# A change to a kernel

A Trainium2 kernel in raw Bass. Each change is traced through the code before it is run; then its result is given, and at the end why.

## The inputs

The reference program's inputs, by name, type and shape:

~~~text
x: float32 [3125, 64]
src: int32 [103125]
dst: int32 [103125]
edge_attr_64: float32 [103125, 64]
L0_gnn_enc_node_w: float32 [64, 64]
L0_gnn_enc_node_b: float32 [64]
L0_gnn_enc_edge_w: float32 [64, 64]
L0_gnn_enc_edge_b: float32 [64]
L0_gnn_ln_g: float32 [4, 64]
L0_gnn_ln_b: float32 [4, 64]
L0_gnn_mlp1_w: float32 [4, 64, 128]
L0_gnn_mlp1_b: float32 [4, 128]
L0_gnn_mlp_ln_g: float32 [4, 128]
L0_gnn_mlp_ln_b: float32 [4, 128]
L0_gnn_mlp2_w: float32 [4, 128, 64]
L0_gnn_mlp2_b: float32 [4, 64]
L0_gnn_t: float32 [4]
~~~

## The kernel

This version passes the check below. Parts that the changes do not touch are left out, as marked.

~~~python
import concourse.bass as bass
from concourse import mybir
from contextlib import ExitStack
P = 128
F = 64
HID = 128
LAYERS = 4
NODES = 3125
EDGES = 103125
NT = -(-NODES // P)
NP_ROWS = NT * P
HALVES = 2
CH = 1024
KT = CH // P
BANK = 512
SLOTS = 3
XS = 4
SQ = 32
NSQ = CH // SQ
FB = F // SQ
NSTORE = P // SQ
EA = -(-EDGES // HALVES)
EB = EDGES - EA
COLS = -(-EA // BANK) * BANK
NBLK = -(-COLS // CH)
TAIL = [512, 512, 256, 128, 128]
WIDTHS = [CH] * ((COLS - sum(TAIL)) // CH) + TAIL
STARTS = [sum(WIDTHS[:_c]) for _c in range(len(WIDTHS))]
NCH = len(WIDTHS)
ROWS = P // HALVES
RC = COLS // ROWS
SKIP = (COLS - EA) // P
BOUNDARY_ROW = NBLK * CH * HALVES
ZERO_ROW = BOUNDARY_ROW + 1
TABLE_ROWS = BOUNDARY_ROW + 2
EPS_MSG = 1e-7
LN_EPS = 1e-5
BIG = 1.5e38
FAR = 1 << 20
GROUPS = [(0, 3), (3, 4), (7, 4), (11, 4), (15, 4), (19, 4), (23, 2)]
NG = len(GROUPS)
TG = 4
H0_GROUPS = [(0, 7), (7, 7), (14, 7), (21, 4)]
KEY_SLOTS = 3
KEEP_CHUNKS = 2
KEEP_SLOTS = 2
NKEEP = -(-NCH // KEEP_CHUNKS)
GB = 5
PIECES_1H = NT // GB
SPLIT = 2
PARTS = [(0, SPLIT), (SPLIT, PIECES_1H)]
CHOSEN = [c for c in range(NCH) if c % 2 == 0 and 4 <= c <= 48]
NB1H = len(CHOSEN)
EARLY = NB1H
PART_SCALE = [2.0 ** 14, 2.0 ** 13, 2.0 ** 11, 2.0 ** 7, 2.0 ** -1]
BANK_COLS = HALVES * BANK
SUB = NB1H * BANK_COLS // P
assert ROWS * RC == COLS and sum(n for _, n in GROUPS) == NT and sum(n for _, n in H0_GROUPS) == NT
def width(c):
    return WIDTHS[c]
def tiles(c):
    return width(c) // P
def first_tile(c):
    return SKIP if c == 0 else 0
def one_hot_bank(layer, c):
    n = CHOSEN.index(c) if c in CHOSEN else None
    return None if layer == 0 and n is not None and n >= EARLY else n
def built_in(layer, n):
    return layer == (0 if n < EARLY else 1)
def banks_before(layer, n):
    return n if layer == 0 else EARLY + (layer - 1) * NB1H + n
def loads_before(layer, n):
    return n if layer == 1 else EARLY + (layer - 2) * NB1H + n
def gathered_tiles(layer, c):
    return tiles(c) if one_hot_bank(layer, c) is None else BANK // P
def part_of(i):
    return 0 if i < SPLIT else 1
def block_of(c):
    return STARTS[c] // CH, STARTS[c] % CH
def keep_chunks(b):
    return range(b * KEEP_CHUNKS, min((b + 1) * KEEP_CHUNKS, NCH))
GATHERS_UP_TO = []
for _g in range(LAYERS * NCH):
    _c = _g % NCH
    GATHERS_UP_TO.append((GATHERS_UP_TO[_g - SLOTS] if _g >= SLOTS else 0) + HALVES * (gathered_tiles(_g // NCH, _c) - first_tile(_c)))
assert sum(WIDTHS) == COLS and NCH % SLOTS == 0 and NCH % 2 == 0 and NT % GB == 0 and SUB * P == NB1H * BANK_COLS
assert all(tiles(c) == KT and c >= 3 for c in CHOSEN)
def gnn_kernel(nc, x_nodes, x_t, dst_stream, src_tiles, src_banks, attr_t, enc_node_w, enc_node_b, enc_edge_w, enc_edge_b,
               ln_g, ln_b, mlp1, mlp_ln_g, mlp_ln_b, mlp2_w, mlp2_b, t_in,
               z_table, rows_table, keep_dram, keys_dram, bits_dram, one_hot_dram, out):
    f32, i32, u8 = mybir.dt.float32, mybir.dt.int32, mybir.dt.uint8
    bf16, fp8 = mybir.dt.bfloat16, mybir.dt.float8e5
    ALU, ACT, AX = mybir.AluOpType, mybir.ActivationFunctionType, mybir.AxisListType
# ... lines 94 to 98 left out
    with ExitStack() as ctx:
        def sb(name, shape, dt=f32):
            return ctx.enter_context(nc.sbuf_tensor(name, shape, dt))
        def slots(name, n, shape, dt=f32):
            return [sb(f"{name}{s}", shape, dt) for s in range(n)]
        def sem(name):
            return ctx.enter_context(nc.semaphore(name))
        def sems(name, n):
            return [sem(f"{name}{s}") for s in range(n)]
# ... lines 108 to 126 left out
        one_hot = sb("one_hot", [P, PIECES_1H, GB, BANK_COLS], fp8)
# ... lines 128 to 150 left out
        x_sb = sb("x_sb", [P, NT, F])
        z_sb = sb("z_sb", [P, NT, F])
        h_sb = sb("h_sb", [P, NT, F])
        agg = sb("agg", [P, NT, 2 * F])
        shared = sb("shared", [P, 4 * TG * HID + 4 * TG * F])
        def carve(at, n, inner):
            return shared[:, at:at + TG * inner * n].rearrange("p (s t e) -> p s t e", s=n, e=inner)
        hid_all, nb_all = carve(0, 2, HID), carve(4 * TG * HID, 2, F)
        hid, nb = [hid_all[:, s] for s in range(2)], [nb_all[:, s] for s in range(2)]
        hidT = [shared[:, (2 + s) * TG * HID:(3 + s) * TG * HID] for s in range(2)]
        z_rest = shared[:, 0:NT * F].rearrange("p (t f) -> p t f", f=F)
        BW = BANK_COLS // 4
        bits_now = [shared[:, 0:(PIECES_1H + 1) * BW], sb("bits_odd", [P, (PIECES_1H + 1) * BW])[:, :]]
        bits_words = [b.bitcast(i32) for b in bits_now]
        lane_bytes = [b[:, PIECES_1H * BW:(PIECES_1H + 1) * BW].bitcast(u8) for b in bits_now]
        lane_bits = shared[:, (PIECES_1H + 1) * BW:(PIECES_1H + 1 + GB) * BW].bitcast(i32)
        lane_miss = shared[:, (PIECES_1H + 1 + GB) * BW:(PIECES_1H + 2 + GB) * BW].bitcast(u8)
        node_in = slots("node_in", 2, [P, TG, F])
        inT = slots("inT", 2, [F + 1, TG * P])
# ... lines 170 to 174 left out
        var1, sd1, rstd1 = (slots(n, 2, [P, TG]) for n in ("var1", "sd1", "rstd1"))
        var2, sd2, rstd2 = (slots(n, 2, [P, TG]) for n in ("var2", "sd2", "rstd2"))
        var3, sd3, rstd3, mean3 = (slots(n, 2, [P, TG]) for n in ("var3", "sd3", "rstd3", "mean3"))
        agg_parts = agg[:, :, :].rearrange("p t (f q j) -> p t f q j", q=2, j=SQ)
        agg_flat = agg[:, :, :].rearrange("p t e -> p (t e)")
        keys = agg_flat[:, 0:RC]
        key_rows = [agg_flat[:, (1 + i) % KEY_SLOTS * RC:((1 + i) % KEY_SLOTS + 1) * RC] for i in range(KEY_SLOTS)]
        dnow = msg[0][:, 0:RC].bitcast(i32)
# ... lines 183 to 210 left out
        X = [ctx.enter_context(nc.psum_tensor(f"X{s}", [P, CH], f32)) for s in range(XS)]
# ... lines 212 to 215 left out
        def ends_at(layer):
            return X[(layer + 1) * NCH % XS][0:1, :]
# ... lines 218 to 220 left out
        params_landed, t_landed, idx_landed, nodes_landed = sem("params_landed"), sem("t_landed"), sem("idx_landed"), sem("nodes_landed")
        pool_set, ident_set, zero_stored = sem("pool_set"), sem("ident_set"), sem("zero_stored")
        keep_ready, keep_stored, keep_landed = sem("keep_ready"), sem("keep_stored"), sems("keep_landed", KEEP_SLOTS)
        banks_landed, bits_steps, bits_ready, bits_stored = sem("banks_landed"), sem("bits_steps"), sem("bits_ready"), sem("bits_stored")
        bits_landed, off_lane, spread, built = sems("bits_landed", 2), sem("off_lane"), sem("spread"), sem("built")
        used, hot_stored, hot_landed = sem("used"), sems("hot_stored", len(PARTS)), sems("hot_landed", len(PARTS))
        split_steps, z_split, attr_used = sem("split_steps"), sem("z_split"), sem("attr_used")
        keys_stored, prep = sem("keys_stored"), sem("prep")
        diag_ready, bounds_ready, h0_ready, h0_copied = sem("diag_ready"), sem("bounds_ready"), sem("h0_ready"), sem("h0_copied")
# ... lines 230 to 250 left out
        N_X, N_DST, N_CONST, N_PARAM = 3, 6, 3, 7
        PREP_CHUNKS = range(1, 1 + NT)
        @block.sync
        def _(sp):
# ... lines 255 to 266 left out
            def load_attr(g):
                if g >= SLOTS:
                    sp.wait_ge(attr_used, g - SLOTS + 1)
                c = g % NCH
                blk, at = block_of(c)
                sp.dma_start(attr[g % SLOTS][:, 0:width(c)], attr_t[blk * P:(blk + 1) * P, at:at + width(c)])\
                    .then_inc(attr_landed[g % SLOTS], 16)
# ... lines 274 to 283 left out
            def store_rows(layer, c, parts):
                g = layer * NCH + c
                blk, at = block_of(c)
                b0 = at // SQ
                n = NSQ - b0 if layer == 0 and c == NCH - 1 else width(c) // SQ
                sp.wait_ge(rows_ready, g + 1)
                for a in parts:
                    sp.dma_start(rows_by_chunk[blk, a, :, b0:b0 + n, :],
                                 rows[g % 2][a * SQ:(a + 1) * SQ, 0:n].rearrange("i b q j -> i b (q j)")).then_inc(stored[g % 2], 16)
            def load_bits(n):
                if n == 0:
                    sp.wait_ge(bits_stored, 16)
                    sp.wait_ge(z_split, 1)
                if n >= 2:
                    sp.wait_ge(built, (n - 1) * PIECES_1H)
                if n >= EARLY:
                    sp.wait_ge(z_split, 2)
                sp.dma_start(bits_now[n % 2].bitcast(u8).rearrange("p (r c) -> p r c", c=BANK_COLS),
                             bits_dram[:, n * BANK_COLS:(n + 1) * BANK_COLS].unsqueeze(0)
                             .broadcast_to([P, PIECES_1H + 1, BANK_COLS])).then_inc(bits_landed[n % 2], 16)
            def store_part(n, part):
                a, b = PARTS[part]
                sp.wait_ge(built, n * PIECES_1H + b)
                sp.dma_start(one_hot_dram[n * P:(n + 1) * P, a:b], one_hot[:, a:b]).then_inc(hot_stored[part], 16)
            load_attr(0)
            sp.wait_ge(consts_set, 4)
# ... lines 310 to 327 left out
            sp.wait_ge(bits_ready, 1)
            sp.dma_start(bits_dram.rearrange("r (q c) -> q r c", c=SUB), bits).then_inc(bits_stored, 16)
            load_bits(0)
            load_bits(1)
# ... lines 332 to 335 left out
            sp.dma_start(b1c[:, :], mlp_ln_b).then_inc(params_landed, 16)
            sp.dma_start(lng[:, :, :], ln_g.broadcast_to([P, LAYERS, F])).then_inc(params_landed, 16)
            sp.dma_start(lnb[:, :, :], ln_b.broadcast_to([P, LAYERS, F])).then_inc(params_landed, 16)
            sp.dma_start(x_sb[:, :, :], x_nodes).then_inc(nodes_landed, 16)
            sp.dma_start(rows_table[ZERO_ROW:ZERO_ROW + 1, :], zero_row[:, :]).then_inc(zero_stored, 16)
            loaded = 3
            for layer in range(LAYERS):
                for c in range(NCH):
# ... lines 344 to 346 left out
                    while loaded <= min(g + SLOTS + 2, (layer + 1) * NCH + SLOTS - 1, LAYERS * NCH - 1):
                        load_attr(loaded)
                        loaded += 1
                    if layer == 1 and c == 0:
                        for n in range(EARLY, min(EARLY + 2, NB1H)):
                            load_bits(n)
                    if layer < 2:
                        for part in range(len(PARTS)):
                            n = one_hot_bank(layer, c + 2 + (part == 0))
                            if n is not None and built_in(layer, n):
                                store_part(n, part)
                        n = one_hot_bank(layer, c + 2)
                        if n is not None and built_in(layer, n) and n + 2 < (EARLY if layer == 0 else NB1H):
                            load_bits(n + 2)
                    store_rows(layer, c, range(NSTORE if c < NCH - 1 else NSTORE // 2))
                sp.wait_ge(ends_ready, layer + 1)
                sp.dma_start(rows_table[BOUNDARY_ROW:BOUNDARY_ROW + 1, :],
                             ends_row[:, :, :, :].rearrange("o f q j -> o (f q j)")).then_inc(ends_stored, 16)
# ... lines 365 to 388 left out
            def settle():
                pool.sem_inc(settled, 1)
# ... lines 391 to 432 left out
        def _(pe):
# ... lines 434 to 445 left out
            def edge_product(layer, c):
                g = layer * NCH + c
                s = g % SLOTS
                pe.wait_ge(attr_landed[s], 16 * (g // SLOTS + 1))
                if g >= XS:
                    pe.wait_ge(num_ready, g - XS + 1)
                for b in range(0, width(c), BANK):
                    last = nc.tensor.matmul(X[g % XS][:, b:b + BANK], enc_edge2[:, :], attr[s][:, b:b + BANK],
                                            start=True, stop=False)
                last.then_inc(attr_used, 1)
            def add_by_one_hot(layer, c, part):
                x = X[(layer * NCH + c) % XS]
                n = one_hot_bank(layer, c)
                if part == 0 and n == 0:
                    pe.wait_ge(z_split, layer + 1)
                if not built_in(layer, n):
                    pe.wait_ge(hot_landed[part], 16 * (loads_before(layer, n) + 1))
                for i in range(*PARTS[part]):
                    if built_in(layer, n):
                        pe.wait_ge(built, n * PIECES_1H + i + 1)
                    for k in range(GB):
                        for third in range(3):
                            for h in range(HALVES):
                                last = nc.tensor.matmul(x[h * F:(h + 1) * F, BANK:CH], z_parts[:, i * GB + k, third, :],
                                                        one_hot[:, i, k, h * BANK:(h + 1) * BANK], start=False,
                                                        stop=(i * GB + k == NT - 1 and third == 2))
                    last.then_inc(used, 1)
            def add_rows(layer, c):
                g = layer * NCH + c
                s = g % SLOTS
                pe.wait_ge(gathered[s], 16 * GATHERS_UP_TO[g])
                for k in range(gathered_tiles(layer, c)):
                    last = nc.tensor.matmul(X[g % XS][:, k * P:(k + 1) * P], gath[s][:, k * P:(k + 1) * P], ident[:, :],
                                            is_transpose=True, start=False,
                                            stop=((k + 1) * P % BANK == 0 or k + 1 == tiles(c)))
                last.then_inc(x_ready, 1)
            def turn_z(q, i, n):
                if q >= 2:
                    pe.wait_ge(in_copied, q - 1)
                for k in range(n):
                    nc.tensor.matmul(in_bank[q % 2][0:F, k * P:(k + 1) * P], z_sb[:, GROUPS[i][0] + k, :], ident[:, :],
                                     is_transpose=True, start=k == 0, stop=False)
            def turn_in(q, n):
                pe.wait_ge(in_ready, q + 1)
                for k in range(n):
                    last = nc.tensor.matmul(in_bank[q % 2][0:F, k * P:(k + 1) * P], node_in[q % 2][:, k, :], ident[:, :],
                                            is_transpose=True, start=False, stop=k == n - 1)
                last.then_inc(in_t, 1)
            def hidden(q, i, n, layer):
                pe.wait_ge(in_copied, q + 1)
                for k in range(n):
                    last = nc.tensor.matmul(hid_bank[q % 2][:, k * HID:(k + 1) * HID], inT[q % 2][:, k * P:(k + 1) * P],
                                            w1[:, layer, :], start=True, stop=True)
                last.then_inc(hidden_ready, 1)
            def turn_hid(q, i, n):
                pe.wait_ge(hid_ready, q + 1)
                for k in range(n):
                    last = nc.tensor.transpose(turn_bank[q % 2][:, k * P:(k + 1) * P], hid[q % 2][:, k, :], ident[:, :])
                last.then_inc(hid_t, 1)
            def convolve(q, i, n, layer):
                pe.wait_ge(hid_copied, q + 1)
                for k in range(n):
                    last = nc.tensor.matmul(conv_bank[q % 2][:, k * F:(k + 1) * F], hidT[q % 2][:, k * P:(k + 1) * P],
                                            w2[:, layer, :], start=True, stop=True)
                last.then_inc(conv_ready, 1)
            for layer in range(LAYERS):
                if layer > 0:
                    pe.wait_ge(h_added, layer * NG)
                edge_product(layer, 0)
                edge_product(layer, 1)
                for c in range(NCH):
                    add_rows(layer, c)
                    if c + 2 < NCH:
                        edge_product(layer, c + 2)
                    if one_hot_bank(layer, c + 1) is not None:
                        add_by_one_hot(layer, c + 1, 1)
                    if one_hot_bank(layer, c + 2) is not None:
                        add_by_one_hot(layer, c + 2, 0)
                g = layer * NCH + NCH - 1
                w = width(NCH - 1)
                pe.wait_ge(last_max, g + 1)
                pe.wait_ge(num_ready, g - XS + 2)
                nc.tensor.matmul(ends_at(layer)[:, 0:P], top[g % 2][:, :], ident[:, :], start=True, stop=True).then_inc(ends_t, 1)
                pe.wait_ge(num_ready, g + 1)
                for n in range(2):
                    last = nc.tensor.matmul(ends_at(layer)[:, (n + 1) * P:(n + 2) * P], state[g % 2][:, n, w - 1:w], ident[:, :],
                                            start=True, stop=True)
                last.then_inc(ends_t, 1)
                pe.wait_ge(ends_ready, layer + 1)
                if layer == 0:
                    pe.wait_ge(weights_ready, 1)
# ... lines 537 to 550 left out
        def _(act):
            def penalties(layer, c):
                g = layer * NCH + c
                s = g % SLOTS
                w = width(c)
                k, at = layer * NKEEP + c // KEEP_CHUNKS, STARTS[c] - STARTS[c - c % KEEP_CHUNKS]
                act.wait_ge(keep_landed[k % KEEP_SLOTS], 16 * HALVES * (k // KEEP_SLOTS + 1))
                if g >= SLOTS:
                    act.wait_ge(num_ready, g - SLOTS + 1)
                nc.scalar.activation(decay[s][:, 0:w], keep8[k % KEEP_SLOTS][:, at:at + w], ACT.Copy,
                                     scale=BIG, bias=-BIG).then_inc(pen_ready, 1)
            def messages(layer, c):
                g = layer * NCH + c
                s = g % SLOTS
                w = width(c)
                act.wait_ge(x_ready, g + 1)
                if g >= SLOTS:
                    act.wait_ge(weighted, g - SLOTS + 1)
                nc.scalar.activation(msg[s][:, 0:w], X[g % XS][:, 0:w], ACT.Relu, bias=edge_bias[:, :]).then_inc(msg_ready, 1)
                act.wait_ge(msg_ready, g + 1)
                nc.scalar.activation(X[g % XS][:, 0:w], msg[s][:, 0:w], ACT.Copy, scale=tcol[:, layer:layer + 1])\
                    .then_inc(tm_ready, 1)
            def exponents(layer, c):
                g = layer * NCH + c
                s = g % SLOTS
                w = width(c)
                x, r = X[g % XS][:, 0:w], decay[s][:, 0:w]
                act.wait_ge(last_max, g + 1)
                act.wait_ge(shifted, g + 1)
                nc.scalar.activation(r, x, ACT.Relu).then_inc(above_ready, 1)
                nc.scalar.activation(x, x, ACT.Relu, scale=-1.0).then_inc(below_ready, 1)
                act.wait_ge(above_ready, g + 1)
                nc.scalar.activation(r, r, ACT.Exp, scale=-1.0).then_inc(decay_ready, 1)
                act.wait_ge(below_ready, g + 1)
                nc.scalar.activation(x, x, ACT.Exp, scale=-1.0).then_inc(exp_ready, 1)
            def spread_lanes(n, ks):
                if ks[0] == 0:
                    act.wait_ge(bits_landed[n % 2], 16 * (n // 2 + 1))
                    if n > 0:
                        act.wait_ge(spread, GB * n)
                    nc.scalar.activation(lane_miss, lane_bytes[n % 2], ACT.Abs, bias=lane_off[:, :]).then_inc(off_lane, 1)
                    act.wait_ge(off_lane, n + 1)
                    if n > 0:
                        act.wait_ge(built, n * PIECES_1H)
                for k in ks:
                    nc.scalar.activation(lane_bits[:, k * BW:(k + 1) * BW].bitcast(u8), lane_miss, ACT.Relu,
                                         bias=bit_value[:, k:k + 1], scale=-float(4 << k)).then_inc(spread, 1)
            def count_keys(i):
                if i == 0:
                    act.wait_ge(rows_found, 1)
                act.wait_ge(keys_gathered[i % KEY_SLOTS], 16 * (i // KEY_SLOTS + 1))
                if i > 0:
                    act.wait_ge(keys_counted, i)
                nc.scalar.activation(junk[:, :], key_rows[i % KEY_SLOTS], ACT.Sign, scale=-1.0, bias=query_under[:, i:i + 1],
                                     accum_out=cnt_eq[:, i:i + 1]).then_inc(counted_under, 1)
                act.wait_ge(counted_under, i + 1)
                nc.scalar.activation(junk[:, :], key_rows[i % KEY_SLOTS], ACT.Sign, scale=-1.0, bias=query_over[:, i:i + 1],
                                     accum_out=cnt_le[:, i:i + 1]).then_inc(keys_counted, 1)
            def load_part(layer, n, part):
                a, b = PARTS[part]
                act.wait_ge(used, (banks_before(layer, n) - 1) * PIECES_1H + b)
                if layer <= 2:
                    act.wait_ge(hot_stored[part], 16 * (EARLY if layer == 1 else NB1H))
                act.dma_start(one_hot[:, a:b].bitcast(f32), one_hot_dram[n * P:(n + 1) * P, a:b].bitcast(f32)).then_inc(hot_landed[part], 16)
            def denominators(layer, i):
                t, n = GROUPS[i]
                act.wait_ge(agg_gathered[i], 16 * n * (layer + 1))
                nc.scalar.activation(nb[(layer * NG + i) % 2][:, 0:n, :].rearrange("p t (f j) -> p t f j", f=FB),
                                     agg_parts[:, t:t + n, :, 0, :], ACT.Copy, bias=1e-16)\
                    .then_inc(nb_ready, 1)
            def copy_in(q, n):
                act.wait_ge(in_t, q + 1)
                nc.scalar.activation(inT[q % 2][0:F, 0:n * P], in_bank[q % 2][0:F, 0:n * P], ACT.Copy).then_inc(in_copied, 1)
            def square_hidden(q, n):
                act.wait_ge(hidden_ready, q + 1)
                for k in range(n):
                    last = nc.scalar.activation(sq1[q % 2][:, k, :], hid_bank[q % 2][:, k * HID:(k + 1) * HID], ACT.Square,
                                                accum_out=var1[q % 2][:, k:k + 1])
                last.then_inc(var1_ready, 1)
            def deviation(count, ready, var, sd, n, scale, done):
                act.wait_ge(ready, count)
                nc.scalar.activation(sd[:, 0:n], var[:, 0:n], ACT.Sqrt, bias=eps_col[:, :], scale=scale).then_inc(done, 1)
            def copy_hid(q, n, layer):
                act.wait_ge(hid_t, q + 1)
                nc.scalar.activation(hidT[q % 2][:, 0:n * P], turn_bank[q % 2][:, 0:n * P], ACT.Relu,
                                     bias=b1c[:, layer:layer + 1], scale=g1c[:, layer:layer + 1]).then_inc(hid_copied, 1)
            def square_y(i, n):
                act.wait_ge(y_ready, i + 1)
                for k in range(n):
                    last = nc.scalar.activation(sq3[i % 2][:, k, :], yn[i % 2][:, k, :], ACT.Square, accum_out=var3[i % 2][:, k:k + 1])
                last.then_inc(var3_ready, 1)
            def write_out(i, t, n):
                act.wait_ge(rstd3_ready, i + 1)
                for k in range(n):
                    last = nc.scalar.activation(x_sb[:, t + k, :], yn[i % 2][:, k, :], ACT.Copy, scale=rstd3[i % 2][:, k:k + 1])
                last.then_inc(fin_ready, 1)
# ... lines 647 to 652 left out
            for layer in range(LAYERS):
                for c in range(NCH):
                    if c == 0:
                        penalties(layer, 0)
                        if layer == 0:
                            act.wait_ge(t_landed, 16)
                    messages(layer, c)
                    n = one_hot_bank(layer, c + 3)
                    building = n is not None and built_in(layer, n)
                    if building:
                        spread_lanes(n, range(0, 2))
                    exponents(layer, c)
# ... lines 665 to 667 left out
                        penalties(layer, c + 1)
                    if layer == 0 and c in PREP_CHUNKS:
                        count_keys(c - PREP_CHUNKS[0])
                    if layer > 0:
                        for part in range(len(PARTS)):
                            n = -1 if c == 0 else one_hot_bank(layer, c + 2 - part)
                            if n is not None and n + 1 < NB1H and not built_in(layer, n + 1):
                                load_part(layer, n + 1, part)
                act.wait_ge(ends_shifted, layer + 1)
                nc.scalar.activation(ends_exp[:, :], ends_shift[:, :], ACT.Exp).then_inc(ends_exped, 1)
                g, c = layer * NCH + NCH - 1, NCH - 1
# ... lines 679 to 682 left out
                for a in range(NSTORE // 2, NSTORE):
                    act.dma_start(rows_by_chunk[blk, a, :, b0:b0 + n, :],
                                  rows[g % 2][a * SQ:(a + 1) * SQ, 0:n].rearrange("i b q j -> i b (q j)")).then_inc(stored[g % 2], 16)
                nc.scalar.activation(sd3[0][:, 0:1], eps_col[:, :], ACT.Sqrt)
                if layer == 0:
# ... lines 688 to 709 left out
        def _(dve):
            v = nc.vector
            class Steps:
                def __init__(self, s, n=0):
                    self.s, self.n = s, n
                def mark(self, ins):
                    self.n += 1
                    ins.then_inc(self.s, 1)
                def wait(self):
                    dve.wait_ge(self.s, self.n)
                def link(self, ins):
                    self.mark(ins)
                    self.wait()
# ... lines 723 to 765 left out
            def turn_state(layer, c, q, done):
                g = layer * NCH + c
                w = width(c)
                v.transpose(rows[g % 2][:, 0:w // SQ, q, :], state[g % 2][:, q, 0:w].rearrange("p (b j) -> p b j", j=SQ))\
                    .then_inc(done, 1)
# ... lines 771 to 816 left out
            def softmax_sums(layer, c):
                running_max(layer, c)
                if c == NCH - 1:
                    ends_maxima(layer)
                if c > 0:
                    numerator_sums(layer, c - 1)
                denominator_sums(layer, c)
                if c == NCH - 1:
                    numerator_sums(layer, c)
            def split_z(layer):
                if layer == 0:
                    dve.wait_ge(h0_copied, len(H0_GROUPS))
                    dve.wait_ge(prep, p.n)
                else:
                    dve.wait_ge(z_ready, layer * NG)
                d = Steps(split_steps, layer * 4)
                d.link(v.tensor_tensor(z_rest, z_sb[:, :, :], scale_of[:, :].unsqueeze(2).broadcast_to([P, NT, F]), ALU.mult))
                d.link(v.tensor_copy(z_parts[:, :, 0, :], z_rest))
                d.link(v.tensor_tensor(z_rest, z_rest, z_parts[:, :, 0, :], ALU.subtract))
                d.link(v.tensor_copy(z_parts[:, :, 1, :], z_rest))
                v.tensor_tensor(z_parts[:, :, 2, :], z_rest, z_parts[:, :, 1, :], ALU.subtract).then_inc(z_split, 1)
# ... lines 838 to 856 left out
                        d.link(ins)
                    else:
                        ins.then_inc(bits_ready, 1)
            def build_part(layer, n, part):
                a, b = PARTS[part]
                if part == 0:
                    dve.wait_ge(bits_landed[n % 2], 16 * (n // 2 + 1))
                    dve.wait_ge(spread, GB * (n + 1))
                if n > 0:
                    dve.wait_ge(used, (banks_before(layer, n) - 1) * PIECES_1H + b)
                    dve.wait_ge(hot_stored[part], 16 * n)
                for i in range(a, b):
                    v.tensor_tensor(one_hot[:, i].rearrange("p k c -> p (k c)").bitcast(i32).rearrange("p (k c) -> p k c", k=GB),
                                    lane_bits.rearrange("p (k c) -> p k c", k=GB),
                                    bits_words[n % 2][:, i * BW:(i + 1) * BW].unsqueeze(1).broadcast_to([P, GB, BW]), ALU.bitwise_and)\
                        .then_inc(built, 1)
            def find_positions():
                dve.wait_ge(keys_counted, NT)
                dve.wait_ge(rows_found, 1)
                p.link(v.tensor_tensor(cnt_eq[:, :], cnt_le[:, :], cnt_eq[:, :], ALU.subtract))
                p.mark(v.tensor_scalar(cnt_eq[:, :], cnt_eq[:, :], 1.0, None, ALU.min))
                p.mark(v.tensor_scalar(cnt_le[:, :], cnt_le[:, :], 0.5, 0.5 * RC, ALU.mult, ALU.add))
                p.mark(v.tensor_scalar(in_b[:, :], row_f[:, :], float(ROWS), None, ALU.is_ge))
                p.link(v.tensor_scalar(pos_f[:, :], row_f[:, :], float(RC), -1.0, ALU.mult, ALU.add))
                p.link(v.tensor_tensor(pos_f[:, :], pos_f[:, :], cnt_le[:, :], ALU.add))
                p.link(v.scalar_tensor_tensor(out=pos_f[:, :], in0=in_b[:, :], scalar=float(-COLS), in1=pos_f[:, :],
                                              op0=ALU.mult, op1=ALU.add))
                p.link(v.scalar_tensor_tensor(out=pos_f[:, :], in0=pos_f[:, :], scalar=float(HALVES), in1=in_b[:, :],
                                              op0=ALU.mult, op1=ALU.add))
                p.link(v.tensor_scalar(to_end[:, :], pos_f[:, :], -1.0, float(BOUNDARY_ROW), ALU.mult, ALU.add))
                p.link(v.tensor_tensor(to_end[:, :], to_end[:, :], at_end[:, :], ALU.mult))
                p.link(v.tensor_tensor(pos_f[:, :], pos_f[:, :], to_end[:, :], ALU.add))
                p.link(v.tensor_scalar(pos_f[:, :], pos_f[:, :], float(-ZERO_ROW), None, ALU.add))
                p.link(v.tensor_tensor(pos_f[:, :], pos_f[:, :], cnt_eq[:, :], ALU.mult))
                p.link(v.tensor_scalar(pos_f[:, :], pos_f[:, :], float(ZERO_ROW), None, ALU.add))
                v.tensor_copy(pos_i[:, :], pos_f[:, :]).then_inc(pos_ready, 1)
            def centre_weights():
                dve.wait_ge(params_landed, 16 * N_PARAM)
                m = Steps(centred)
                m.mark(v.tensor_reduce(out=w1_mean[:, :], in_=w1[:, :, :], op=ALU.add, axis=AX.X))
                m.mark(v.tensor_reduce(out=w2_mean[:, :], in_=w2[:, :, :], op=ALU.add, axis=AX.X))
                m.link(v.tensor_reduce(out=b2_mean[:, :], in_=b2[:, :, :], op=ALU.add, axis=AX.X))
                m.mark(v.tensor_scalar(lnb_minus[:, :, :], lnb[:, :, :], -1.0, None, ALU.mult))
                m.mark(v.tensor_scalar(w1_mean[:, :], w1_mean[:, :], 1.0 / HID, None, ALU.mult))
                m.mark(v.tensor_scalar(w2_mean[:, :], w2_mean[:, :], 1.0 / F, None, ALU.mult))
                m.link(v.tensor_scalar(b2_mean[:, :], b2_mean[:, :], 1.0 / F, None, ALU.mult))
                m.mark(v.tensor_tensor(w1[:, :, :], w1[:, :, :], w1_mean[:, :].unsqueeze(2).broadcast_to([F + 1, LAYERS, HID]),
                                       ALU.subtract))
                m.mark(v.tensor_tensor(w2[:, :, :], w2[:, :, :], w2_mean[:, :].unsqueeze(2).broadcast_to([HID, LAYERS, F]),
                                       ALU.subtract))
                m.link(v.tensor_tensor(b2[:, :, :], b2[:, :, :], b2_mean[:, :].unsqueeze(2).broadcast_to([P, LAYERS, F]),
                                       ALU.subtract))
                m.link(v.tensor_copy(h_sb[:, :, :], b2[:, 0:1, :].broadcast_to([P, NT, F])))
                v.memset(junk[:, 0:1], 0.0).then_inc(weights_ready, 1)
# ... lines 911 to 927 left out
            def root(count, ready, sd, rstd, n):
                dve.wait_ge(ready, count)
                ns.link(v.reciprocal(rstd[:, 0:n], sd[:, 0:n]))
            def scaled(dst, src, rstd, n, size):
                return v.tensor_tensor(dst, src, rstd[:, 0:n].unsqueeze(2).broadcast_to([P, n, size]), ALU.mult)
# ... lines 933 to 996 left out
            for layer in range(LAYERS):
                split_z(layer)
                for c in range(NCH):
                    softmax_sums(layer, c)
                    n = one_hot_bank(layer, c + 3)
                    if n is not None and built_in(layer, n):
                        build_part(layer, n, 0)
                    n = one_hot_bank(layer, c + 2)
                    if n is not None and built_in(layer, n):
                        build_part(layer, n, 1)
                    if layer == 0:
                        if c == PREP_CHUNKS[-1] + 1:
                            find_positions()
                            centre_weights()
                    elif c == 0:
# ... lines 1012 to 1016 left out
def kernel(x, src, dst, edge_attr_64, L0_gnn_enc_node_w, L0_gnn_enc_node_b, L0_gnn_enc_edge_w, L0_gnn_enc_edge_b,
# ... lines 1018 to 1022 left out
    def arr(a):
        return np.asarray(a)
    x, src, dst, attr = arr(x), arr(src), arr(dst), arr(edge_attr_64)
    x_pad = np.zeros((NP_ROWS, F), x.dtype)
    x_pad[:NODES] = x
    def streams(a, front):
        s = np.zeros((HALVES, front + COLS) + a.shape[1:], a.dtype)
        s[0, front + COLS - EA:] = a[:EA]
        s[1, front + COLS - EB:] = a[EA:][::-1]
        return s
    def chunked(a):
        s = np.zeros((HALVES, NBLK * CH) + a.shape[2:], a.dtype)
        s[:, :COLS] = a
        return s.reshape((HALVES, NBLK) + ((CH,) if a.ndim > 2 else (KT, P)) + a.shape[2:])
    dst_s = streams(dst, 1)
    dst_s[0, :1 + COLS - EA] = -1
    dst_s[1, :1 + COLS - EB] = FAR
    dst_s[0, 0], dst_s[1, 0] = -2, 2 * FAR
    src_s = chunked(streams(src, 0)).transpose(3, 1, 2, 0).reshape(P, NBLK * KT * HALVES)
    src_b = np.stack([streams(src, 0)[:, c * CH + BANK:(c + 1) * CH] for c in CHOSEN]).reshape(P, SUB)
    attr_s = chunked(streams(attr, 0)).transpose(1, 0, 3, 2).reshape(NBLK * P, CH)
    nxt = list(range(1, LAYERS)) + [0]
    mlp1 = np.concatenate([arr(L0_gnn_mlp1_w), arr(L0_gnn_mlp1_b)[:, None, :]], axis=1)
# ... lines 1046 to 1067 left out
    args = [nc.dram_tensor(k, a.shape, mybir.dt.from_np(a.dtype), kind="ExternalInput").ap() for k, a in arrays.items()]
    f32 = mybir.dt.float32
    args.append(nc.dram_tensor("z_table", (NP_ROWS, F), f32).ap())
    args.append(nc.dram_tensor("rows_table", (TABLE_ROWS, 2 * F), f32).ap())
    args.append(nc.dram_tensor("keep_dram", (HALVES, COLS), mybir.dt.uint8).ap())
    args.append(nc.dram_tensor("keys_dram", (P, RC), f32).ap())
    args.append(nc.dram_tensor("bits_dram", (PIECES_1H + 1, NB1H * BANK_COLS), mybir.dt.uint8).ap())
    args.append(nc.dram_tensor("one_hot_dram", (NB1H * P, PIECES_1H, GB, BANK_COLS), mybir.dt.float8e5).ap())
    args.append(nc.dram_tensor("y_out", (NODES, F), f32, kind="ExternalOutput").ap())
# ... lines 1077 to 1080 left out
~~~

## The check

Each version is built for the chip and then run in the instruction-level simulator with its race detector on. The run must end, and the outputs must be finite and agree with the reference within bounds. A version can fail by a data race, a semaphore race, a deadlock, NaN or inf, wrong values, a read of memory that it has not written, or a refusal by the build. The simulator fills memory that was never written with NaN and refuses most reads of bytes that still belong to an earlier tile.

## Change 1, to the kernel above

~~~diff
--- before.py
+++ after.py
@@ -49,9 +49,11 @@
 PIECES_1H = NT // GB
 SPLIT = 2
 PARTS = [(0, SPLIT), (SPLIT, PIECES_1H)]
-CHOSEN = [c for c in range(NCH) if c % 2 == 0 and 4 <= c <= 48]
-NB1H = len(CHOSEN)
-EARLY = NB1H
+HOT_SLOTS = 2
+FIRST_CHOSEN = [c for c in range(NCH) if c % 2 == 0 and 4 <= c <= 48]
+CHOSEN = [c for c in range(NCH) if (c % 2 == 0 or c % 8 == 5) and 4 <= c <= 48]
+BANKS = sorted(set(FIRST_CHOSEN + CHOSEN))
+NB1H = len(BANKS)
 PART_SCALE = [2.0 ** 14, 2.0 ** 13, 2.0 ** 11, 2.0 ** 7, 2.0 ** -1]
 BANK_COLS = HALVES * BANK
 SUB = NB1H * BANK_COLS // P
@@ -62,19 +64,20 @@
     return width(c) // P
 def first_tile(c):
     return SKIP if c == 0 else 0
-def one_hot_bank(layer, c):
-    n = CHOSEN.index(c) if c in CHOSEN else None
-    return None if layer == 0 and n is not None and n >= EARLY else n
-def built_in(layer, n):
-    return layer == (0 if n < EARLY else 1)
-def banks_before(layer, n):
-    return n if layer == 0 else EARLY + (layer - 1) * NB1H + n
-def loads_before(layer, n):
-    return n if layer == 1 else EARLY + (layer - 2) * NB1H + n
+def chosen(layer):
+    return FIRST_CHOSEN if layer == 0 else CHOSEN
+def bank_of(c):
+    return BANKS.index(c) if c in BANKS else None
+def pieces_before(layer, c):
+    past = len(FIRST_CHOSEN) + (layer - 1) * len(CHOSEN) if layer > 0 else 0
+    return PIECES_1H * (past + sum(k < c for k in chosen(layer)))
+def hot_slot(c):
+    return CHOSEN.index(c) % HOT_SLOTS
+def loads_before(layer, c):
+    per_layer = sum(hot_slot(k) == hot_slot(c) for k in CHOSEN)
+    return (layer - 1) * per_layer + CHOSEN.index(c) // HOT_SLOTS
 def gathered_tiles(layer, c):
-    return tiles(c) if one_hot_bank(layer, c) is None else BANK // P
-def part_of(i):
-    return 0 if i < SPLIT else 1
+    return BANK // P if c in chosen(layer) else tiles(c)
 def block_of(c):
     return STARTS[c] // CH, STARTS[c] % CH
 def keep_chunks(b):
@@ -84,7 +87,7 @@
     _c = _g % NCH
     GATHERS_UP_TO.append((GATHERS_UP_TO[_g - SLOTS] if _g >= SLOTS else 0) + HALVES * (gathered_tiles(_g // NCH, _c) - first_tile(_c)))
 assert sum(WIDTHS) == COLS and NCH % SLOTS == 0 and NCH % 2 == 0 and NT % GB == 0 and SUB * P == NB1H * BANK_COLS
-assert all(tiles(c) == KT and c >= 3 for c in CHOSEN)
+assert all(tiles(c) == KT and c >= 4 for c in BANKS)
 def gnn_kernel(nc, x_nodes, x_t, dst_stream, src_tiles, src_banks, attr_t, enc_node_w, enc_node_b, enc_edge_w, enc_edge_b,
                ln_g, ln_b, mlp1, mlp_ln_g, mlp_ln_b, mlp2_w, mlp2_b, t_in,
                z_table, rows_table, keep_dram, keys_dram, bits_dram, one_hot_dram, out):
@@ -151,19 +154,24 @@
         x_sb = sb("x_sb", [P, NT, F])
         z_sb = sb("z_sb", [P, NT, F])
         h_sb = sb("h_sb", [P, NT, F])
-        agg = sb("agg", [P, NT, 2 * F])
-        shared = sb("shared", [P, 4 * TG * HID + 4 * TG * F])
+        BW = BANK_COLS // 4
+        HOT_WORDS = PIECES_1H * GB * BANK_COLS // 4
+        N_SHARED, N_AGG, N_BITS = 4 * TG * HID + 4 * TG * F, NT * 2 * F, (PIECES_1H + 1) * BW
+        between = sb("between", [P, N_SHARED + N_AGG + N_BITS])
+        shared = between[:, 0:N_SHARED]
+        agg = between[:, N_SHARED:N_SHARED + N_AGG].rearrange("p (t e) -> p t e", e=2 * F)
+        hot = [one_hot, between[:, 0:HOT_WORDS].bitcast(fp8).rearrange("p (i k c) -> p i k c", i=PIECES_1H, k=GB)]
         def carve(at, n, inner):
             return shared[:, at:at + TG * inner * n].rearrange("p (s t e) -> p s t e", s=n, e=inner)
         hid_all, nb_all = carve(0, 2, HID), carve(4 * TG * HID, 2, F)
         hid, nb = [hid_all[:, s] for s in range(2)], [nb_all[:, s] for s in range(2)]
         hidT = [shared[:, (2 + s) * TG * HID:(3 + s) * TG * HID] for s in range(2)]
         z_rest = shared[:, 0:NT * F].rearrange("p (t f) -> p t f", f=F)
-        BW = BANK_COLS // 4
-        bits_now = [shared[:, 0:(PIECES_1H + 1) * BW], sb("bits_odd", [P, (PIECES_1H + 1) * BW])[:, :]]
+        bits_now = [shared[:, 0:N_BITS], between[:, N_SHARED + N_AGG:N_SHARED + N_AGG + N_BITS]]
         bits_words = [b.bitcast(i32) for b in bits_now]
         lane_bytes = [b[:, PIECES_1H * BW:(PIECES_1H + 1) * BW].bitcast(u8) for b in bits_now]
-        lane_bits = shared[:, (PIECES_1H + 1) * BW:(PIECES_1H + 1 + GB) * BW].bitcast(i32)
+        lane_bits = [shared[:, (PIECES_1H + 1) * BW:(PIECES_1H + 1 + GB) * BW].bitcast(i32),
+                     x_sb[:, :, :].rearrange("p t f -> p (t f)")[:, 0:GB * BW].bitcast(i32)]
         lane_miss = shared[:, (PIECES_1H + 1 + GB) * BW:(PIECES_1H + 2 + GB) * BW].bitcast(u8)
         node_in = slots("node_in", 2, [P, TG, F])
         inT = slots("inT", 2, [F + 1, TG * P])
@@ -175,8 +183,8 @@
         var1, sd1, rstd1 = (slots(n, 2, [P, TG]) for n in ("var1", "sd1", "rstd1"))
         var2, sd2, rstd2 = (slots(n, 2, [P, TG]) for n in ("var2", "sd2", "rstd2"))
         var3, sd3, rstd3, mean3 = (slots(n, 2, [P, TG]) for n in ("var3", "sd3", "rstd3", "mean3"))
-        agg_parts = agg[:, :, :].rearrange("p t (f q j) -> p t f q j", q=2, j=SQ)
-        agg_flat = agg[:, :, :].rearrange("p t e -> p (t e)")
+        agg_parts = agg.rearrange("p t (f q j) -> p t f q j", q=2, j=SQ)
+        agg_flat = between[:, N_SHARED:N_SHARED + N_AGG]
         keys = agg_flat[:, 0:RC]
         key_rows = [agg_flat[:, (1 + i) % KEY_SLOTS * RC:((1 + i) % KEY_SLOTS + 1) * RC] for i in range(KEY_SLOTS)]
         dnow = msg[0][:, 0:RC].bitcast(i32)
@@ -223,7 +231,7 @@
         keep_ready, keep_stored, keep_landed = sem("keep_ready"), sem("keep_stored"), sems("keep_landed", KEEP_SLOTS)
         banks_landed, bits_steps, bits_ready, bits_stored = sem("banks_landed"), sem("bits_steps"), sem("bits_ready"), sem("bits_stored")
         bits_landed, off_lane, spread, built = sems("bits_landed", 2), sem("off_lane"), sem("spread"), sem("built")
-        used, hot_stored, hot_landed = sem("used"), sems("hot_stored", len(PARTS)), sems("hot_landed", len(PARTS))
+        used, hot_stored, hot_landed = sem("used"), sems("hot_stored", len(PARTS)), [sems(f"hot_landed{s}_", len(PARTS)) for s in range(HOT_SLOTS)]
         split_steps, z_split, attr_used = sem("split_steps"), sem("z_split"), sem("attr_used")
         keys_stored, prep = sem("keys_stored"), sem("prep")
         diag_ready, bounds_ready, h0_ready, h0_copied = sem("diag_ready"), sem("bounds_ready"), sem("h0_ready"), sem("h0_copied")
@@ -296,8 +304,6 @@
                     sp.wait_ge(z_split, 1)
                 if n >= 2:
                     sp.wait_ge(built, (n - 1) * PIECES_1H)
-                if n >= EARLY:
-                    sp.wait_ge(z_split, 2)
                 sp.dma_start(bits_now[n % 2].bitcast(u8).rearrange("p (r c) -> p r c", c=BANK_COLS),
                              bits_dram[:, n * BANK_COLS:(n + 1) * BANK_COLS].unsqueeze(0)
                              .broadcast_to([P, PIECES_1H + 1, BANK_COLS])).then_inc(bits_landed[n % 2], 16)
@@ -336,7 +342,6 @@
             sp.dma_start(b1c[:, :], mlp_ln_b).then_inc(params_landed, 16)
             sp.dma_start(lng[:, :, :], ln_g.broadcast_to([P, LAYERS, F])).then_inc(params_landed, 16)
             sp.dma_start(lnb[:, :, :], ln_b.broadcast_to([P, LAYERS, F])).then_inc(params_landed, 16)
-            sp.dma_start(x_sb[:, :, :], x_nodes).then_inc(nodes_landed, 16)
             sp.dma_start(rows_table[ZERO_ROW:ZERO_ROW + 1, :], zero_row[:, :]).then_inc(zero_stored, 16)
             loaded = 3
             for layer in range(LAYERS):
@@ -347,17 +352,17 @@
                     while loaded <= min(g + SLOTS + 2, (layer + 1) * NCH + SLOTS - 1, LAYERS * NCH - 1):
                         load_attr(loaded)
                         loaded += 1
-                    if layer == 1 and c == 0:
-                        for n in range(EARLY, min(EARLY + 2, NB1H)):
-                            load_bits(n)
-                    if layer < 2:
+                    if layer == 0:
                         for part in range(len(PARTS)):
-                            n = one_hot_bank(layer, c + 2 + (part == 0))
-                            if n is not None and built_in(layer, n):
+                            n = bank_of(c + 2 + (part == 0))
+                            if n is not None:
                                 store_part(n, part)
-                        n = one_hot_bank(layer, c + 2)
-                        if n is not None and built_in(layer, n) and n + 2 < (EARLY if layer == 0 else NB1H):
+                        n = bank_of(c + 2)
+                        if n is not None and n + 2 < NB1H:
                             load_bits(n + 2)
+                    if layer == LAYERS - 1 and c == 0:
+                        sp.wait_ge(built, NB1H * PIECES_1H)
+                        sp.dma_start(x_sb[:, :, :], x_nodes).then_inc(nodes_landed, 16)
                     store_rows(layer, c, range(NSTORE if c < NCH - 1 else NSTORE // 2))
                 sp.wait_ge(ends_ready, layer + 1)
                 sp.dma_start(rows_table[BOUNDARY_ROW:BOUNDARY_ROW + 1, :],
@@ -455,19 +460,21 @@
                 last.then_inc(attr_used, 1)
             def add_by_one_hot(layer, c, part):
                 x = X[(layer * NCH + c) % XS]
-                n = one_hot_bank(layer, c)
-                if part == 0 and n == 0:
+                if part == 0 and c == chosen(layer)[0]:
                     pe.wait_ge(z_split, layer + 1)
-                if not built_in(layer, n):
-                    pe.wait_ge(hot_landed[part], 16 * (loads_before(layer, n) + 1))
+                if layer == 0:
+                    bank = one_hot
+                else:
+                    bank = hot[hot_slot(c)]
+                    pe.wait_ge(hot_landed[hot_slot(c)][part], 16 * (loads_before(layer, c) + 1))
                 for i in range(*PARTS[part]):
-                    if built_in(layer, n):
-                        pe.wait_ge(built, n * PIECES_1H + i + 1)
+                    if layer == 0:
+                        pe.wait_ge(built, bank_of(c) * PIECES_1H + i + 1)
                     for k in range(GB):
                         for third in range(3):
                             for h in range(HALVES):
                                 last = nc.tensor.matmul(x[h * F:(h + 1) * F, BANK:CH], z_parts[:, i * GB + k, third, :],
-                                                        one_hot[:, i, k, h * BANK:(h + 1) * BANK], start=False,
+                                                        bank[:, i, k, h * BANK:(h + 1) * BANK], start=False,
                                                         stop=(i * GB + k == NT - 1 and third == 2))
                     last.then_inc(used, 1)
             def add_rows(layer, c):
@@ -517,9 +524,9 @@
                     add_rows(layer, c)
                     if c + 2 < NCH:
                         edge_product(layer, c + 2)
-                    if one_hot_bank(layer, c + 1) is not None:
+                    if c + 1 in chosen(layer):
                         add_by_one_hot(layer, c + 1, 1)
-                    if one_hot_bank(layer, c + 2) is not None:
+                    if c + 2 in chosen(layer):
                         add_by_one_hot(layer, c + 2, 0)
                 g = layer * NCH + NCH - 1
                 w = width(NCH - 1)
@@ -590,10 +597,10 @@
                         act.wait_ge(spread, GB * n)
                     nc.scalar.activation(lane_miss, lane_bytes[n % 2], ACT.Abs, bias=lane_off[:, :]).then_inc(off_lane, 1)
                     act.wait_ge(off_lane, n + 1)
-                    if n > 0:
-                        act.wait_ge(built, n * PIECES_1H)
+                    if n > 1:
+                        act.wait_ge(built, (n - 1) * PIECES_1H)
                 for k in ks:
-                    nc.scalar.activation(lane_bits[:, k * BW:(k + 1) * BW].bitcast(u8), lane_miss, ACT.Relu,
+                    nc.scalar.activation(lane_bits[n % 2][:, k * BW:(k + 1) * BW].bitcast(u8), lane_miss, ACT.Relu,
                                          bias=bit_value[:, k:k + 1], scale=-float(4 << k)).then_inc(spread, 1)
             def count_keys(i):
                 if i == 0:
@@ -606,12 +613,19 @@
                 act.wait_ge(counted_under, i + 1)
                 nc.scalar.activation(junk[:, :], key_rows[i % KEY_SLOTS], ACT.Sign, scale=-1.0, bias=query_over[:, i:i + 1],
                                      accum_out=cnt_le[:, i:i + 1]).then_inc(keys_counted, 1)
-            def load_part(layer, n, part):
+            def load_part(layer, j, part):
                 a, b = PARTS[part]
-                act.wait_ge(used, (banks_before(layer, n) - 1) * PIECES_1H + b)
-                if layer <= 2:
-                    act.wait_ge(hot_stored[part], 16 * (EARLY if layer == 1 else NB1H))
-                act.dma_start(one_hot[:, a:b].bitcast(f32), one_hot_dram[n * P:(n + 1) * P, a:b].bitcast(f32)).then_inc(hot_landed[part], 16)
+                if layer == 1:
+                    act.wait_ge(hot_stored[part], 16 * NB1H)
+                if j >= HOT_SLOTS:
+                    act.wait_ge(used, pieces_before(layer, CHOSEN[j - HOT_SLOTS]) + b)
+                else:
+                    act.wait_ge(used, pieces_before(layer, 0))
+                if j == 1:
+                    act.wait_ge(z_split, layer + 1)
+                n = bank_of(CHOSEN[j])
+                act.dma_start(hot[j % HOT_SLOTS][:, a:b].bitcast(f32), one_hot_dram[n * P:(n + 1) * P, a:b].bitcast(f32))\
+                    .then_inc(hot_landed[j % HOT_SLOTS][part], 16)
             def denominators(layer, i):
                 t, n = GROUPS[i]
                 act.wait_ge(agg_gathered[i], 16 * n * (layer + 1))
@@ -657,8 +671,17 @@
                         if layer == 0:
                             act.wait_ge(t_landed, 16)
                     messages(layer, c)
-                    n = one_hot_bank(layer, c + 3)
-                    building = n is not None and built_in(layer, n)
+                    if layer > 0:
+                        if c == 0:
+                            for j in range(HOT_SLOTS):
+                                for part in range(len(PARTS)):
+                                    load_part(layer, j, part)
+                        for part in range(len(PARTS)):
+                            j = CHOSEN.index(c + 1 - part) + HOT_SLOTS if c + 1 - part in CHOSEN else len(CHOSEN)
+                            if j < len(CHOSEN):
+                                load_part(layer, j, part)
+                    n = bank_of(c + 3)
+                    building = layer == 0 and n is not None
                     if building:
                         spread_lanes(n, range(0, 2))
                     exponents(layer, c)
@@ -668,11 +691,6 @@
                         penalties(layer, c + 1)
                     if layer == 0 and c in PREP_CHUNKS:
                         count_keys(c - PREP_CHUNKS[0])
-                    if layer > 0:
-                        for part in range(len(PARTS)):
-                            n = -1 if c == 0 else one_hot_bank(layer, c + 2 - part)
-                            if n is not None and n + 1 < NB1H and not built_in(layer, n + 1):
-                                load_part(layer, n + 1, part)
                 act.wait_ge(ends_shifted, layer + 1)
                 nc.scalar.activation(ends_exp[:, :], ends_shift[:, :], ACT.Exp).then_inc(ends_exped, 1)
                 g, c = layer * NCH + NCH - 1, NCH - 1
@@ -857,17 +875,18 @@
                         d.link(ins)
                     else:
                         ins.then_inc(bits_ready, 1)
-            def build_part(layer, n, part):
+            def build_part(n, part):
                 a, b = PARTS[part]
                 if part == 0:
                     dve.wait_ge(bits_landed[n % 2], 16 * (n // 2 + 1))
                     dve.wait_ge(spread, GB * (n + 1))
                 if n > 0:
-                    dve.wait_ge(used, (banks_before(layer, n) - 1) * PIECES_1H + b)
+                    if BANKS[n - 1] in FIRST_CHOSEN:
+                        dve.wait_ge(used, pieces_before(0, BANKS[n - 1]) + b)
                     dve.wait_ge(hot_stored[part], 16 * n)
                 for i in range(a, b):
                     v.tensor_tensor(one_hot[:, i].rearrange("p k c -> p (k c)").bitcast(i32).rearrange("p (k c) -> p k c", k=GB),
-                                    lane_bits.rearrange("p (k c) -> p k c", k=GB),
+                                    lane_bits[n % 2].rearrange("p (k c) -> p k c", k=GB),
                                     bits_words[n % 2][:, i * BW:(i + 1) * BW].unsqueeze(1).broadcast_to([P, GB, BW]), ALU.bitwise_and)\
                         .then_inc(built, 1)
             def find_positions():
@@ -998,13 +1017,11 @@
                 split_z(layer)
                 for c in range(NCH):
                     softmax_sums(layer, c)
-                    n = one_hot_bank(layer, c + 3)
-                    if n is not None and built_in(layer, n):
-                        build_part(layer, n, 0)
-                    n = one_hot_bank(layer, c + 2)
-                    if n is not None and built_in(layer, n):
-                        build_part(layer, n, 1)
                     if layer == 0:
+                        if bank_of(c + 3) is not None:
+                            build_part(bank_of(c + 3), 0)
+                        if bank_of(c + 2) is not None:
+                            build_part(bank_of(c + 2), 1)
                         if c == PREP_CHUNKS[-1] + 1:
                             find_positions()
                             centre_weights()
@@ -1039,7 +1056,7 @@
     dst_s[1, :1 + COLS - EB] = FAR
     dst_s[0, 0], dst_s[1, 0] = -2, 2 * FAR
     src_s = chunked(streams(src, 0)).transpose(3, 1, 2, 0).reshape(P, NBLK * KT * HALVES)
-    src_b = np.stack([streams(src, 0)[:, c * CH + BANK:(c + 1) * CH] for c in CHOSEN]).reshape(P, SUB)
+    src_b = np.stack([streams(src, 0)[:, c * CH + BANK:(c + 1) * CH] for c in BANKS]).reshape(P, SUB)
     attr_s = chunked(streams(attr, 0)).transpose(1, 0, 3, 2).reshape(NBLK * P, CH)
     nxt = list(range(1, LAYERS)) + [0]
     mlp1 = np.concatenate([arr(L0_gnn_mlp1_w), arr(L0_gnn_mlp1_b)[:, None, :]], axis=1)
~~~

### Trace

1. The diff, hunk by hunk.
- Constants: `CHOSEN` gains the chunks with `c % 8 == 5`; `FIRST_CHOSEN` keeps the old list for layer 0; `BANKS` is the union.
- Helpers: `bank_of`, `pieces_before`, `hot_slot` and a new `loads_before` replace the old ones.
- SBUF: `shared`, `agg` and the odd bits buffer become slices of `between`. `hot[1]` overlays them, and `lane_bits[1]` overlays `x_sb`.
- Semaphores: `hot_landed` is now per slot and part.
- SP: `load_bits` loses its wait for `z_split` 2 (the wait for 1 at n == 0 stays), the `x_nodes` load moves to layer 3, and all bits are loaded and banks stored in layer 0.
- PE: `add_by_one_hot` reads `one_hot` in layer 0 and `hot[slot]` later.
- ACT: `spread_lanes` alternates `lane_bits`; `load_part` runs per slot.
- DVE: `build_part` builds every bank in layer 0.
- Host: `src_b` follows `BANKS`.

2. Sizes. EA = 51563, COLS = 51712, and there are 49 full chunks plus 5 tail chunks, so NCH = 54. `FIRST_CHOSEN` has 23 entries. Chunks 5, 13, 21, 29, 37 and 45 are added, so `CHOSEN` and `BANKS` have 29 entries and SUB = 29 * 1024 / 128 = 232. Every chosen chunk is at most 48, so it is full width and the assertion holds. `between` has 3072 + 3200 + 1536 = 7808 words, the same bytes as the three old tensors.

3. `hot[1]` takes words 0:6400, which is all of `shared`, all of `agg` and 128 words of the odd bits buffer. Can its first load meet the node phase or `z_rest`? For j == 1 ACT runs `act.wait_ge(z_split, layer + 1)`. The last instruction of `split_z` raises that count, after its wait `dve.wait_ge(z_ready, layer * NG)`. The last builds are earlier in the linked DVE sequence. The tail of `nodes` is partly left out, but the printed wait covers `z_rest` directly.

4. Reuse of a hot slot. For j = 2, ACT waits `used` at `pieces_before(layer, CHOSEN[0]) + b`. In layer 1 that is 5 * 23 + 2 = 117 for part 0. PE raises `used` once per piece in its program order, chunk 4 part 0 giving 116 and 117. Next comes the order on PE with neighbouring chunks: at c = 3 the loop runs `add_by_one_hot(layer, 4, 1)` and then `add_by_one_hot(layer, 5, 0)`. Parts therefore stay in chunk order, because the `c + 1` call precedes the `c + 2` call. The count is sound on PE.

5. `lane_bits[1]` in `x_sb`. Who else writes `x_sb` in layer 0? The load is now after `sp.wait_ge(built, NB1H * PIECES_1H)`, that is 145, so all DVE reads of the lanes are done. The consumer of `nodes_landed` lies in left-out lines; it is not judged here.
In `spread_lanes(n)`, `lane_miss` is guarded by `spread` at GB * n, and the lane buffer of n - 2 by `built` at (n - 1) * 5. That last wait depends on the order in which `built` is raised, which step 6 examines.

6. The DVE build order, by hand in layer 0. After `softmax_sums(0, c)` the code runs `build_part(bank_of(c + 3), 0)` and only then `build_part(bank_of(c + 2), 1)`. PARTS is [(0, 2), (2, 5)].
- c = 1: chunk 4 is bank 0, part 0. Pieces 0 and 1 raise `built` to 2.
- c = 2: `bank_of(5)` = 1, so bank 1 part 0 comes first and raises `built` to 4. Then bank 0 part 1 writes pieces 2, 3 and 4 at `built` 5, 6 and 7.
- c = 3: `bank_of(6)` = 2, so bank 2 part 0 raises it to 9; then bank 1 part 1 raises it to 12.
- c = 4: bank 2 part 1 raises it to 15.
In the old list no two chosen chunks were neighbours, so the two calls never both applied and the order was bank by bank.

7. What does PE wait for? `pe.wait_ge(built, bank_of(c) * PIECES_1H + i + 1)`. For chunk 4, part 1, the first piece is i = 2, with bank 0: the wait is 3. By step 6, value 3 is raised by the first piece of bank 1 part 0. `one_hot[:, 2]` of bank 0 is written only with the increment to 5. PE may therefore read `one_hot[:, 2]` two increments early, and pieces 3 and 4 likewise (waits 4 and 5, writes counted 6 and 7).

8. Does another edge order that read after the write? PE reaches `add_by_one_hot(0, 4, 1)` at c = 3, after `add_rows(0, 3)` and `edge_product(0, 5)`. The latter waits `num_ready` at 5 - 4 + 1 = 2, which by `softmax_sums` is met by `numerator_sums(0, 1)` at DVE c = 2, before the builds of that trip. The gathers and `attr_landed` do not come from these writes. Earlier, `add_by_one_hot(0, 4, 0)` waits only `z_split` 1 and `built` up to 2. Nothing covers the write.
The Trainium skill's overview page says that engines run in parallel and synchronise only through semaphores, so no implicit order helps.

9. Could the schedule stall before that point? `build_part(1, 0)` waits `used` at 0 + 2, from PE's part 0 of chunk 4, and `hot_stored[0]` at 16. SP stores bank 0 part 0 at c = 1 after `built` 2. Its `bits_landed[1]` comes from `load_bits(1)`, and `spread` 10 from ACT at c = 2, where n = 1 has no `built` wait. All of these can be met, so DVE passes on to 3 and 4. PE's wait for 3 is released while DVE has yet to start bank 0 part 1.

10. Other places with the same count. SP runs `store_part(1, 1)` at c = 3 after `built` 10, but bank 1 part 1 finishes at 12, so the DMA can read pieces 3 and 4 while DVE writes them. `store_part(1, 0)` waits 7, met late but safely. `store_part(0, 1)` waits 5 while its pieces end at 7; on SP it stands behind the wait for 7, so it is covered. `load_bits(2)` waits 5 but also follows that 7. The pattern repeats at chunks 12 to 14, and so on.
The SP waits at c = 3 (12, then 10) are met by DVE's builds of that trip: `build_part(1, 1)` needs `used` 5, which PE raises after waits no higher than 5. No cycle shows.

11. Weighing. The certain fault is the unordered access of `one_hot[:, 2:5]` between DVE's build of bank 0 part 1 and PE's matmuls for chunk 4; the store of bank 1 part 1 follows it. It is the first use of those pieces, so the premature read may also find bytes never written, giving a NaN or an unwritten read as a second label. `built` rises from one engine in one order, so the count itself is not contested; what is unordered is the memory. The forecast is that the race detector reports a data race on `one_hot` in layer 0.

Verdict before the run: it fails with a data race (chance of passing: 4 in 100).

### Result

The version read memory that it had not written, or went out of bounds.

~~~text
RuntimeError: Attempt to read data for sbuf tensor one_hot (id: 26) accessed memory that's uninitialized
~~~

## Trying a fix

Steps 6 and 7 found it: the uninitialized read of `one_hot` is likely PE's of `one_hot[:, 2]`, released at `built` 3 by bank 1's first piece. Building the older bank's part 1 first restores the numbering for PE, and for step 10's store and `load_bits` too.

~~~diff
--- before.py
+++ after.py
@@ -1019,8 +1019,8 @@
                     softmax_sums(layer, c)
                     if layer == 0:
+                        if bank_of(c + 2) is not None:
+                            build_part(bank_of(c + 2), 1)
                         if bank_of(c + 3) is not None:
                             build_part(bank_of(c + 3), 0)
-                        if bank_of(c + 2) is not None:
-                            build_part(bank_of(c + 2), 1)
                         if c == PREP_CHUNKS[-1] + 1:
                             find_positions()
~~~

After the swap, `built` reaches 5 with bank 0, 7 and 10 with bank 1, then 12 with bank 2, so every printed wait names its own piece. The new order could deadlock, but `build_part(1, 1)` needs only `used` 5 and `hot_stored[1]` 16, both reachable after `built` 7. The main risk is a fault in layers 1 to 3, where `hot[1]` overlays `agg` and left-out lines take part. Chance of passing: 82 in 100.

The patched version passed the check.

The pass confirms that building in bank order removes the unwritten read and leaves no second fault that the check finds; the patched version was not run on a chip. The patch cures the fault, adds no wait and keeps every part of the change. It gives up only starting the next bank's part 0 before the older bank's part 1. Step 10's store and `load_bits(2)` needed no mending: earlier SP waits, 12 and 7, already covered them. No other printed place needs the swap.

## Why change 1 failed

The rule comes from the code: a wait for N on `built` proves a given piece only if that piece is among the first N that DVE builds. PE computes N from the bank's index, so its waits are sure to name the right pieces when the pieces are built in bank order. Before the change, `CHOSEN` held even chunks only, so the two build calls never both applied in one trip and either order of them gave that sequence. A chip would be harmed (not run): the Trainium skill's overview says engines synchronise only through semaphores, so PE could multiply leftover bytes.

The trace in hindsight. Steps 6 to 8 reached the cause; step 11 chose the wrong label. It admitted that this is "the first use of those pieces" yet ranked the unwritten read as "a second label". Step 7's own numbers pointed the other way: no earlier bank exists, so a read taken in that gap meets unwritten bytes before any conflicting write.

Step 10 also claims a race in `store_part(1, 1)`, and step 11 repeats it ("the store of bank 1 part 1 follows it"). That is false. In the failing version's `for part in range(len(PARTS))`, `store_part(2, 0)` goes first at c = 3 and waits for 2 * 5 + 2 = 12, exactly where bank 1 part 1 ends; step 10 itself later lists "12, then 10". In the patched version bank 1 ends at 10, so that store's wait is right by itself.

Step 5 left the lane buffer open. `spread_lanes(2)` waits for only 5, but its bits load sits behind SP's wait for 7, which closes it in the failing version too.

To carry over. When a longer list makes neighbouring items eligible in one loop trip, recount a shared progress semaphore in the producer's real order against each consumer's index formula. If the early wait guards the first use of the bytes, consider an unwritten read ahead of a race report.
